# A change to a kernel

A Trainium2 kernel in raw Bass. Each change is traced through the code before it is run; then its result is given, and at the end why.

## The inputs

The reference program's inputs, by name, type and shape:

~~~text
L0_attn_hidden_states: float32 [8, 256, 512]
L0_attn_w_in: float32 [1284, 512]
L0_attn_conv_w: float32 [768, 4]
L0_attn_conv_b: float32 [768]
L0_attn_A_log: float32 [4]
L0_attn_D: float32 [4]
L0_attn_dt_bias: float32 [4]
L0_attn_w_out: float32 [512, 512]
L0_attn_ln1_w: float32 [512]
L0_attn_ln2_w: float32 [512]
L0_attn_gate_w: float32 [1792, 512]
L0_attn_up_w: float32 [1792, 512]
L0_attn_down_w: float32 [512, 1792]
L0_ffn_W_up: float32 [512, 512]
L0_ffn_gate_w: float32 [4, 512]
L0_ffn_expert_bias: float32 [4]
L0_ffn_lora_A: float32 [4, 8, 512]
L0_ffn_lora_B: float32 [4, 512, 8]
~~~

## The kernel

This version passes the check below. Parts that the changes do not touch are left out, as marked.

~~~python
from contextlib import ExitStack
import concourse.bass as bass
from concourse import mybir
F32 = mybir.dt.float32
F16 = mybir.dt.float16
BF16 = mybir.dt.bfloat16
I32 = mybir.dt.int32
ALU = mybir.AluOpType
ACT = mybir.ActivationFunctionType
AX = mybir.AxisListType
P = 128
D = 512
KB = D // P
SEQ = 256
TILES = SEQ // P
GROUPS = 8
H = 4
TAPS = 4
FBLK = 14
XBC = 6
E = 4
# ... lines 22 to 29 stand in the diff
S_LATE = S_MIX + 3 * (FBLK - EARLY)
S_LIN = 52
UNITS = S_LIN + KB
SLOTS = UNITS + SHIFT
# ... lines 34 to 51 left out
    def __init__(self, eng, sem, per, wait=None):
        self.eng, self.sem, self.per, self.wait = eng, sem, per, wait or eng.wait_ge
    def group(self, g):
        self.g, self.k = g, 0
    def __call__(self, ins, wait=True):
# ... lines 57 to 60 left out
    def close(self):
        assert self.k == self.per, (self.sem, self.k)
def build(nc, x, w_in, w_dt, w_out, w_gate, w_up, w_down, w_lin, w_gl, lora_b, cols, rows, ln_rows, out):
# ... lines 64 to 66 left out
    with ctx:
        def sb(name, shape, dt=F32):
            return ctx.enter_context(nc.sbuf_tensor(name, shape, dt))
# ... lines 70 to 72 left out
        def sem(name):
            if name not in made:
                made[name] = ctx.enter_context(nc.semaphore(name))
            return made[name]
        W = sb("weights", [P, SLOTS, 512])
        wo = sb("w_out_t", [P, KB, 512])
        Wh = W[:].bitcast(F16).rearrange("p u (s n) -> p u s n", s=2)
        dt_raw = sb("dt_raw", [P, KB, H])[:]
        dt_w = sb("dt_w", [P, 2, KB, H], F16)
        gl_w = sb("gl_w", [P, 2, KB, E + E * R], F16)
# ... lines 83 to 93 left out
        ones = sb("ones", [P, P])
# ... lines 95 to 101 stand in the diff
        h01 = sb("h01", [P, TILES, D])
        hn = sb("hn", [P, TILES, D])
        ht = sb("ht", [P, 2, KB, SEQ], F16)
        pad = sb("conv_pad", [P, XBC, TAPS - 1 + SEQ])
        xbc = sb("xbc", [P, XBC, SEQ])
        sz = sb("silu_z", [P, H, SEQ])
        tok = sb("tok", [P, 3, P])
# ... lines 109 to 111 left out
        dts = sb("dts", [P, 6, TILES, H])
        a_t = sb("a_t", [P, TILES, H])
        ra = sb("ra", [P, TILES, H, P])
        dec = sb("dec", [P, TILES, H, P])
        w0 = sb("w0", [P, H])
        tdt = hn[:].rearrange("p t (h q) -> p t h q", h=H)
        xw = hn[:, 0].rearrange("p (h q) -> p h q", h=H)
        ce = hn[:, 1].rearrange("p (h q) -> p h q", h=H)
        y = sb("y", [P, H, SEQ])
        ss = sb("sumsq", [P, 2, TILES])
        h2t = sb("h2t", [P, 2, KB, SEQ], F16)
# ... lines 123 to 128 stand in the diff
        h3t = sb("h3t", [P, 2, KB, SEQ], F16)
        gl_raw = h3t[:, 1].rearrange("p k q -> p (k q)").bitcast(F32)[:, 0:KB * (E + E * R)]\
# ... lines 131 to 148 left out
        GU = [ps("gu0"), ps("gu1")]
        ACC = [ps("acc0"), ps("acc1")]
        WA = [ps("wa0"), ps("wa1"), ps("wa2")]
        WC = ps("wc")
        T_IN, T_GATE, T_UP, T_DOWN, T_LIN = range(5)
# ... lines 154 to 169 stand in the diff
        def pieces_of(t):
# ... lines 171 to 221 stand in the diff
            return GU[0] if alone(g) and b == 1 else WC
        def u_bank(g, j):
            return ACC[j] if alone(g) else WC
        split_d, split_p, small_split = sem("split_d"), sem("split_p"), sem("small_split")
        s_piece = [sem(f"piece{n}_loaded") for n in range(len(PIECES))]
        wo_loaded = sem("wo_loaded")
        small_loaded, lora_loaded = sem("small_loaded"), sem("lora_loaded")
        x_loaded, xc_loaded, stored = sem("x_loaded"), sem("xc_loaded"), sem("stored")
        masks_made = sem("masks_made")
        def prev(g, per, k, eng, s):
            if not (isinstance(g, int) and g == 0):
# ... lines 233 to 239 stand in the diff
                step(i + 1, i, i - 1)
            step(None, GROUPS - 1, GROUPS - 2)
            step(None, None, GROUPS - 1)
        @block.sync
        def _(sp):
# ... lines 245 to 277 left out
        def _(pool):
# ... lines 279 to 282 left out
            nc.gpsimd.memset(pad[:, :, 0:TAPS - 1], 0.0).then_inc(masks_made, 1)
            nc.gpsimd.memset(c_half[:, 0:2], -0.5).then_inc(masks_made, 1)
            nc.gpsimd.memset(c_half[:, 2:4], -1.0).then_inc(masks_made, 1)
            pool.wait_ge(masks_made, 7)
            nc.gpsimd.affine_select(out=ident[:], in_=ident[:], compare_op=ALU.not_equal, fill=1.0, base=0,
                                    pattern=[[-1, P]], channel_multiplier=1).then_inc(masks_made, 1)
            nc.gpsimd.affine_select(out=tri[:], in_=tri[:], compare_op=ALU.is_ge, fill=0.0, base=0,
                                    pattern=[[1, P]], channel_multiplier=-1).then_inc(masks_made, 1)
            nc.gpsimd.affine_select(out=below[:], in_=below[:], compare_op=ALU.is_gt, fill=0.0, base=0,
                                    pattern=[[-1, P]], channel_multiplier=1).then_inc(masks_made, 1)
            pool.wait_ge(masks_made, 10)
# ... lines 294 to 315 stand in the diff
                chain(nc.gpsimd.tensor_scalar(dst, var, factor, shift, ALU.mult, ALU.add))
                nc.gpsimd.tensor_tensor(dst, dst, c_half[:, 0:TILES], ALU.pow).then_inc(ready, 1)
            def a_norm(g):
                wait_apart(sem("stats_a_ready"), g + 1)
                inv_std(chain_a, s_a[:, 1], mv_a[:, :, 1], 1.0 + EPS, EPS * EPS, sem("rstd2_a_ready"))
                inv_std(chain_a, s_a[:, 0], mv_a[:, :, 1], 1.0, EPS, sem("rstd_a_ready"))
            def a_scan_in(g):
# ... lines 323 to 329 left out
            def a_tdt(g):
                for j in range(TILES):
                    nc.gpsimd.tensor_tensor(tdt[:, j], tri[:].unsqueeze(1).broadcast_to([P, H, P]),
                                            dts[:, 4, j].unsqueeze(2).broadcast_to([P, H, P]), ALU.mult)\
                        .then_inc(sem("tdt_ready"), 1)
            def a_xd(g):
                prev(g, 2, 2, pool, sem("o_ps_ready"))
                wait_apart(sem("xbc_ready"), g * 3 + 1)
                for h in range(H):
                    nc.gpsimd.tensor_scalar(y[:, h], xbc[:, 0], rowt[:, 4 + h:5 + h], None, ALU.mult)\
                        .then_inc(sem("xd_ready"), 1)
            def a_xw(g):
# ... lines 342 to 353 stand in the diff
                inv_std(chain_a, ss[:, 1], ss[:, 0], 1.0 / D, EPS, sem("rms_ready"))
# ... lines 355 to 363 left out
            def step(a, b, c):
                if a is not None:
                    chain_a.group(a)
                if c is not None:
# ... lines 368 to 393 stand in the diff
                if a is not None:
                    a_ce(a)
# ... lines 396 to 398 left out
                if a is not None:
                    a_rms(a)
                    chain_a.close()
# ... lines 402 to 407 stand in the diff
            chain_a = Chain(eng, sem("act_a"), 2)
# ... lines 409 to 430 stand in the diff
                    prev(g, 2, 2, eng, sem("z_ps_ready"))
                    nc.scalar.activation(ht[:, 0, 2 * b:2 * b + 2].rearrange("p k s -> p (k s)"),
                                         WA[b][:], ACT.Copy).then_inc(sem("ht_hi"), 1)
            XB_BANK = [2, 0, 1]
            def a_conv(g, b):
# ... lines 436 to 439 left out
                    prev(g, 2, 2, eng, sem("att_ps_ready"))
                    prev(g, 1, 1, eng, sem("ce_ready"))
                    prev(g, 4, 4, eng, sem("xd_ready"))
                for m in range(2):
                    c = 2 * b + m
                    nc.scalar.activation(xbc[:, c], src[:, m * SEQ:(m + 1) * SEQ], ACT.Identity,
                                         bias=conv_b[:, c:c + 1],
                                         scale=cw[:, c * TAPS + TAPS - 1:c * TAPS + TAPS])\
                        .then_inc(sem("tap_ready"), 1)
                nc.scalar.activation(pad[:, 2 * b:2 * b + 2, TAPS - 1:],
                                     src[:].rearrange("p (m s) -> p m s", m=2), ACT.Copy)\
                    .then_inc(sem("pad_ready"), 1)
            def a_silu(g, b):
                eng.wait_ge(sem("conv_ready"), g * XBC + 2 * b + 2)
                nc.scalar.activation(xbc[:, 2 * b:2 * b + 2], xbc[:, 2 * b:2 * b + 2], ACT.Silu)\
                    .then_inc(sem("xbc_ready"), 1)
# ... lines 456 to 462 stand in the diff
                chain_a(nc.scalar.activation(dts[:, 1], dts[:, 0], ACT.Abs))
                chain_a(nc.scalar.activation(dts[:, 2], dts[:, 1], ACT.Exp, scale=-1.0))
                nc.scalar.activation(dts[:, 3], dts[:, 2], ACT.Ln, bias=1.0).then_inc(sem("log_ready"), 1)
            def a_tok(g):
                eng.wait_ge(sem("tok_ps_ready"), g + 1)
                prev(g, 2, 2, eng, sem("y_ps_ready"))
                nc.scalar.activation(tok[:].rearrange("p m s -> p (m s)"), WA[2][:, 0:3 * P], ACT.Copy)\
                    .then_inc(sem("tok_ready"), 1)
            def a_exp(g, n):
# ... lines 472 to 485 stand in the diff
                if j == 0:
                    prev(g, 2, 2, eng, sem("h2t_ps_ready"))
                nc.scalar.activation(hn[:, j], h01[:, j], ACT.Square, accum_out=ss[:, 0, j:j + 1])\
                    .then_inc(sem("sumsq_ready"), 1)
            def a_t2(g):
                for b in range(2):
                    eng.wait_ge(sem("h2t_ps_ready"), g * 2 + b + 1)
                    prev(g, FBLK, FBLK, eng, sem("gu_ready"))
                    nc.scalar.activation(h2t[:, 0, 2 * b:2 * b + 2].rearrange("p k s -> p (k s)"),
                                         WA[1 + b][:], ACT.Copy).then_inc(sem("h2t_hi"), 1)
# ... lines 496 to 522 left out
            def c_u(g, j):
                eng.wait_ge(sem("u_ps_ready"), g * 2 + j + 1)
                nc.scalar.activation(h3[:, j], u_bank(g, j)[:], ACT.Copy, scale=inv_lin).then_inc(sem("u_ready"), 1)
# ... lines 526 to 532 left out
                    8: lambda g: c_u(g, 0), 9: lambda g: c_u(g, 1)}
# ... lines 534 to 544 stand in the diff
                    if a is not None and f in A_AT:
                        A_AT[f](a)
                    if c is not None and f in C_AT:
# ... lines 548 to 553 stand in the diff
            setup = Chain(dve, sem("dve_setup"), 0)
            setup.group(0)
# ... lines 556 to 558 left out
            chain_a = Chain(dve, sem("dve_a"), 20, wait_apart)
            chain_c = Chain(dve, sem("dve_c"), 19, wait_apart)
            def ln_row(n):
# ... lines 562 to 571 left out
            def prep_norms(n):
# ... lines 573 to 575 left out
                nc.vector.tensor_tensor_reduce(
# ... lines 577 to 580 left out
                    .then_inc(sem("gram_read"), 1)
                dve.wait_ge(sem("gram_read"), m + 1)
            def small_max(raw, col):
                m = norms[:, col:col + 1]
                setup(nc.vector.tensor_reduce(m, raw, AX.XY, ALU.max, apply_absolute_value=True))
# ... lines 586 to 594 stand in the diff
                for t in range(t0, t1):
                    nc.vector.tensor_scalar(square[:, (t - t0) * P:(t - t0 + 1) * P], ident[:], big[:, t:t + 1],
# ... lines 597 to 603 stand in the diff
                setup(nc.vector.tensor_scalar(m, m, TINY_SQ, BF_SLACK, ALU.max, ALU.mult))
                setup(nc.vector.tensor_single_scalar(m.bitcast(I32), m.bitcast(I32), 24, ALU.logical_shift_right))
                setup(nc.vector.tensor_scalar(m.bitcast(I32), m.bitcast(I32), -1, EXP_TOP, ALU.mult, ALU.add))
# ... lines 607 to 612 stand in the diff
                    setup(nc.vector.tensor_scalar(cw[:], conv_w, inv_in, None, ALU.mult))
# ... lines 614 to 620 stand in the diff
                    setup(nc.vector.tensor_scalar(up_to_act, act_scale, inv_up, None, ALU.mult))
                if c == 2:
# ... lines 623 to 634 stand in the diff
                setup(nc.vector.tensor_tensor(lora_rest, lora_raw, lora_1[:], ALU.subtract))
                setup(nc.vector.tensor_copy(lora_2[0:n], lora_rest[0:n]))
                setup(nc.vector.tensor_tensor(lora_2[0:n], lora_rest[0:n], lora_2[0:n], ALU.subtract))
                setup(nc.vector.tensor_copy(lora_2[n:2 * n], lora_raw[n:2 * n]))
# ... lines 639 to 664 stand in the diff
                chain(nc.vector.bn_aggr(mv[:, 0], st[:, 0]), wait=False)
                nc.vector.bn_aggr(mv[:, 1], st[:, 1]).then_inc(done, 1)
            def a_stats(g):
                dve.wait_ge(x_loaded, g * 16 + 16)
                prev(g, 1, 1, dve, sem("rstd_a_ready"))
                stats(chain_a, xa, stats_a, mv_a, sem("stats_a_ready"))
            def a_center(g):
# ... lines 672 to 693 left out
                                            ALU.subtract).then_inc(sem("ht_ready"), 1)
            def a_conv(g, b):
                dve.wait_ge(sem("pad_ready"), g * 3 + b + 1)
# ... lines 697 to 709 left out
                        dve.wait_ge(sem("conv_part"), g * 6 + b * 2 + k + 1)
# ... lines 711 to 717 stand in the diff
                dve.wait_ge(sem("log_ready"), g + 1)
                v, e, log, t, s = dts[:, 0], dts[:, 2], dts[:, 3], dts[:, 1], dts[:, 5]
# ... lines 720 to 731 left out
            def flat(t):
                return t.rearrange("p h q -> p (h q)")
            def a_dec(g, j):
                dve.wait_ge(sem("exp_ready"), g * 3 + j + 1)
# ... lines 736 to 742 left out
            def a_att(g, j):
                dve.wait_ge(sem("att_ps_ready"), g * 2 + j + 1)
                nc.vector.tensor_tensor(flat(dec[:, j]), flat(dec[:, j]), WA[[2, 1][j]][:], ALU.mult)\
                    .then_inc(sem("attw_ready"), 1)
            def a_y(g, j):
                dve.wait_ge(sem("y_ps_ready"), g * 2 + j + 1)
                dve.wait_ge(sem("xd_ready"), g * 4 + 4)
                dve.wait_ge(sem("sz_ready"), g * 2 + 2)
# ... lines 751 to 755 left out
            def a_h1(g, j):
                dve.wait_ge(sem("o_ps_ready"), g * 2 + j + 1)
                nc.vector.tensor_tensor(h01[:, j], WA[[2, 0][j]][:], h01[:, j], ALU.add)\
                    .then_inc(sem("h1_ready"), 1)
            def a_h2(g, j):
                dve.wait_ge(sem("rms_ready"), g + 1)
                nc.vector.scalar_tensor_tensor(hn[:, j], h01[:, j], ss[:, 1, j:j + 1], lnt[:, 1],
                                               ALU.mult, ALU.mult).then_inc(sem("h2_ready"), 1)
# ... lines 764 to 856 left out
            A_AT = {1: lambda g: a_t1(g), 2: lambda g: a_conv(g, 0), 3: lambda g: (a_conv(g, 1), a_dtv(g)),
# ... lines 858 to 860 left out
                    12: lambda g: (a_h2(g, 0), a_h2(g, 1))}
            C_AT = {1: lambda g: c_x1(g), 2: lambda g: c_stats2(g), 3: lambda g: c_h3(g), 4: lambda g: c_t3(g, 0),
# ... lines 863 to 885 stand in the diff
                    if f == 0:
                        if a is not None and not (isinstance(a, int) and a == 0):
# ... lines 888 to 898 left out
                if b is not None:
# ... lines 900 to 905 stand in the diff
            def mm(dst, left, right, start, stop):
                return nc.tensor.matmul(dst, left, right, start=start, stop=stop)
            PAIRS = [(0, 0), (0, 1), (1, 0)]
            def split_product(dst, lefts, rights, start=True, stop=True):
                todo = [(lf[a], rt[b]) for lf, rt in zip(lefts, rights) for a, b in PAIRS]
                for n, (lf, rt) in enumerate(todo):
                    last = mm(dst, lf, rt, start and n == 0, stop and n == len(todo) - 1)
                return last
            def weight(u, k):
                return [Wh[:, u, s, k * P:(k + 1) * P] for s in range(2)]
            def tokens(t, k, j=None):
                q = slice(0, SEQ) if j is None else slice(j * P, j * P + P)
                return [t[:, s, k, q] for s in range(2)]
            def transposed(src, bank, b, ready):
                for k in range(2):
                    for j in range(TILES):
# ... lines 922 to 939 stand in the diff
                        last = mm(gram_bank(n)[:, (u - a) * P:(u - a + 1) * P], v, v, k == 0, k == KB - 1)
                last.then_inc(sem("gram_ready"), 1)
            def spread(c):
                t0, t1 = CHAINS[c]
                pe.wait_ge(sem("diag_ready"), t1)
                mm(WC[:, 0:(t1 - t0) * P], ones[:], square[:, 0:(t1 - t0) * P], True, True)\
                    .then_inc(sem("spread_ready"), 1)
            def a_t1(g):
# ... lines 948 to 953 left out
            def channels(g, units, bank, ready):
                for m, u in enumerate(units):
                    if isinstance(g, int) and g == 0:
                        wait_split(pe, [u])
                    last = split_product(bank[:, m * SEQ:(m + 1) * SEQ], [weight(u, k) for k in range(KB)],
                                         [tokens(ht, k) for k in range(KB)])
                last.then_inc(ready, 1)
            def a_in(g, b):
                pe.wait_ge(sem("ht_ready"), g * 2 + 2)
                if b == 0:
# ... lines 964 to 979 stand in the diff
                for n, (c, j) in enumerate([(0, 0), (0, 1), (1, 0)]):
                    last = nc.tensor.transpose(WA[2][:, n * P:(n + 1) * P], xbc[:, c, j * P:(j + 1) * P], ident[:])
                last.then_inc(sem("tok_ps_ready"), 1)
            def flat(t):
# ... lines 984 to 990 stand in the diff
                mm(WA[[0, 1, 0][n]][:], (below if n < TILES else ones)[:], flat(ra[:, min(n, 1)]), True, True)\
                    .then_inc(sem("dec_ps_ready"), 1)
            def a_att(g, j):
                if j == 0:
                    pe.wait_ge(sem("tok_ready"), g + 1)
                    pe.wait_ge(sem("xbc_ready"), g * 3 + 3)
                else:
                    pe.wait_ge(sem("exp_ready"), g * 3 + 2)
                q = slice(j * P, j * P + P)
                mm(WA[[2, 1][j]][:], xbc[:, 1, q], xbc[:, 2:6, q], True, True)\
                    .then_inc(sem("att_ps_ready"), 1)
# ... lines 1002 to 1008 stand in the diff
                    mm(WA[0][:], tok[:, 0], flat(dec[:, 0]), True, True).then_inc(sem("y_ps_ready"), 1)
                else:
                    pe.wait_ge(sem("attw_ready"), g * 2 + 2)
                    pe.wait_ge(sem("state_ready"), g + 1)
# ... lines 1013 to 1019 stand in the diff
# ... lines 1020 to 1022 left out
                for k in range(KB):
                    last = mm(bank[:], y[:, k, j * P:(j + 1) * P], wo[:, k], k == 0, k == KB - 1)
                last.then_inc(sem("o_ps_ready"), 1)
            def a_t2(g):
# ... lines 1027 to 1109 left out
            A_AT = {1: lambda g: a_t1(g), 2: lambda g: a_in(g, 0), 3: lambda g: (a_in(g, 1), a_in(g, 2), a_dt(g)),
# ... lines 1111 to 1113 left out
                    10: lambda g: a_o(g, 0), 11: lambda g: a_o(g, 1), 13: lambda g: a_t2(g)}
# ... lines 1115 to 1129 stand in the diff
                        pe.wait_ge(sem("lora_split"), 2)
# ... lines 1131 to 1136 left out
                    if c is not None and f in C_AT:
# ... lines 1138 to 1143 stand in the diff
    return f % RING
# ... lines 1145 to 1182 left out
~~~

## The check

Each version is built for the chip and then run in the instruction-level simulator with its race detector on. The run must end, and the outputs must be finite and agree with the reference within bounds. A version can fail by a data race, a semaphore race, a deadlock, NaN or inf, wrong values, a read of memory that it has not written, or a refusal by the build. The simulator fills memory that was never written with NaN and refuses most reads of bytes that still belong to an earlier tile. The race detector takes semaphore waits and drains, with what follows from them, as order. Queue order serves between TensorE's matmuls and transposes, except in the row-tile case below; on another engine it does not order a compute instruction's write after an earlier compute instruction's read, whatever the distance. It also counts as data races, when nothing orders them, two engines on one PSUM bank and 32-partition quadrant, reads included; two matmuls from different row tiles of one tiling mode into one bank and quadrant; and two Pool instructions in which different Q7 cores both read or both write the same 16 partitions, the cores being counted from each operand's start partition. A wait on an engine's compute instruction covers its earlier compute instructions. Most reads of SBUF or PSUM bytes last written under another tensor's name are refused, padding included.

## Change 1, to the kernel above

~~~diff
--- before.py
+++ after.py
@@ -22,8 +22,8 @@
 R = 8
 EPS = 1e-5
 SHIFT = 4
-EARLY = 6
-AHEAD = 2
+EARLY = 3
+AHEAD = 1
 S_GU = 10
 S_DOWN = S_GU + 2 * EARLY
 S_MIX = S_DOWN + AHEAD
@@ -95,7 +95,7 @@
         sv = sb("scale_v", [P, 5])
         iv = sb("scale_inv", [P, 5])
         big = sb("biggest", [P, 5])
-        norms = sb("norms", [P, 20])
+        norms = sb("norms", [P, 21])
         bound = sb("bound", [P, 10])
         c_half = sb("minus_half", [P, 4])
         xa = sb("xa", [P, TILES, D])
@@ -123,6 +123,8 @@
         h1b = sb("h1b", [P, TILES, D])
         sg = sb("sg", [P, 2, SEQ])
         act = sb("act", [P, 4, 2, SEQ], F16)
+        first_xw, first_ce = [act[:, 2 * m:2 * m + 2].rearrange("p r s q -> p (r s q)").bitcast(F32)
+                              .rearrange("p (h q) -> p h q", h=H) for m in range(2)]
         mlp = W[:, UNITS:UNITS + TILES]
         x1 = W[:, UNITS + TILES:SLOTS]
         h3 = sb("h3", [P, TILES, D])
@@ -154,16 +156,16 @@
         inv_in, inv_gate, inv_up, inv_down_w, inv_lin = [iv[:, t:t + 1] for t in range(5)]
         inv_dt, inv_gl = inv_in, inv_lin
         CHAINS = [(T_IN, T_GATE), (T_GATE, T_DOWN), (T_DOWN, T_LIN + 1)]
-        NORM_COLS = [(0, 6), (6, 10), (10, 14), (14, 18), (18, 20)]
-        DT_COL, GL_COL = 5, 19
+        NORM_COLS = [(0, 6), (6, 10), (10, 14), (14, 19), (19, 21)]
+        DT_COL, GL_COL = 5, 20
         act_scale = bound[:, 0:1]
         up_to_act = bound[:, 1:2]
         inv_down = bound[:, 2:3]
         ln_scale = bound[:, 4:6]
-        FS = [(0, 4), (4, EARLY), (EARLY, 10), (10, FBLK)]
+        FS = [(0, EARLY), (EARLY, 7), (7, 11), (11, FBLK)]
         PIECES = [(T_IN, a, a + 2) for a in range(0, 10, 2)]
         PIECES += [(t, a, b) for a, b in FS for t in (T_GATE, T_UP)]
-        PIECES += [(T_DOWN, a, b) for a, b in ((0, AHEAD), (AHEAD, 6), (6, 10), (10, FBLK))]
+        PIECES += [(T_DOWN, a, b) for a, b in ((0, AHEAD), (AHEAD, 5), (5, 9), (9, 12), (12, FBLK))]
         PIECES += [(T_LIN, 0, KB)]
         SOURCE = {T_IN: w_in, T_GATE: w_gate, T_UP: w_up, T_DOWN: w_down, T_LIN: w_lin}
         SLOT = {T_IN: lambda u: u, T_GATE: s_gate, T_UP: s_up, T_DOWN: s_down, T_LIN: lambda k: S_LIN + k}
@@ -171,51 +173,42 @@
             return [n for n, p in enumerate(PIECES) if p[0] == t]
         def raw_of(n):
             t, a, b = PIECES[n]
-            first, step = SLOT[t](a) + SHIFT, SLOT[t](a + 1) - SLOT[t](a)
+            first, step = SLOT[t](a) + SHIFT, SLOT[t](a + 1) - SLOT[t](a) if b > a + 1 else 1
             return W[:, first:first + step * (b - a - 1) + 1:step]
         def norm_col(n):
             t = PIECES[n][0]
             return NORM_COLS[t][0] + pieces_of(t).index(n)
-        in_order = {}
-        def at(step, f, *jobs):
-            in_order.setdefault((step, f), []).extend(jobs)
-        def grams(t, *ns):
-            return [("gram", t, pieces_of(t)[n]) for n in ns]
-        def split(t, *us):
-            return ("split", t, [SLOT[t](u) for u in us])
-        at(0, 0, *grams(T_IN, 0, 1, 2))
-        at(0, 2, *grams(T_IN, 3, 4), ("diag", 0, None), ("scale", 0, None), split(T_IN, 0, 1, 2, 3, 4, 5))
-        at(0, 3, ("small", T_IN, None), split(T_IN, 6, 7, 8, 9))
-        at(0, 4, *grams(T_GATE, 0), *grams(T_UP, 0), *grams(T_GATE, 1), *grams(T_UP, 1))
-        at(0, 5, *grams(T_GATE, 2), *grams(T_UP, 2))
-        at(0, 6, *grams(T_GATE, 3), *grams(T_UP, 3), ("diag", 1, None), ("scale", 1, None))
-        for f in range(EARLY):
-            at(0, 6 + f, split(T_GATE, f), split(T_UP, f))
-        at(0, 11, *grams(T_DOWN, 0, 1, 2))
-        at(0, 12, *grams(T_DOWN, 3), *grams(T_LIN, 0), ("diag", 2, None))
-        at(0, 13, ("scale", 2, None), split(T_DOWN, 0, 1))
-        for f in range(FBLK - EARLY):
-            at(1, f, split(T_GATE, f + EARLY), split(T_UP, f + EARLY), split(T_DOWN, f + AHEAD))
-        at(1, 8, split(T_DOWN, 10, 11))
-        at(1, 9, split(T_DOWN, 12, 13))
-        at(1, 10, split(T_LIN, 0, 1))
-        at(1, 11, split(T_LIN, 2, 3))
-        at(1, 12, ("small", T_LIN, None))
-        at(1, 13, ("lora", None, None))
-        order = [u for key in sorted(in_order) for kind, _, us in in_order[key] if kind == "split" for u in us]
-        assert order == list(range(UNITS))
-        path = {u: "p" if 6 <= u < S_GU or u >= S_GU and u % 3 == 2 else "d" for u in order}
+        IN, GATE, UP, DOWN, LIN = [pieces_of(t) for t in range(5)]
+        def slots(t, *us):
+            return [SLOT[t](u) for u in us]
+        later = {f: [(T_GATE, slots(T_GATE, f + EARLY)), (T_UP, slots(T_UP, f + EARLY)),
+                     (T_DOWN, slots(T_DOWN, f + AHEAD))] for f in range(FBLK - EARLY)}
+        later[11] = [(T_DOWN, slots(T_DOWN, 12, 13))]
+        later[12] = [(T_LIN, slots(T_LIN, 0, 1, 2, 3))]
+        order = list(range(UNITS))
+        path = {u: "p" if 6 <= u < S_GU or u in slots(T_UP, *range(1, FBLK)) else "d" for u in order}
+        by_pool = [u for u in order if path[u] == "p"]
         rank = {u: sum(path[v] == path[u] for v in order[:u]) for u in order}
-        gram_order = [n for key in sorted(in_order) for kind, _, n in in_order[key] if kind == "gram"]
-        assert sorted(gram_order) == list(range(len(PIECES)))
+        gram_order = IN + [n for m in range(4) for n in (GATE[m], UP[m])] + DOWN + LIN
         chain_of = {t: c for c, (a, b) in enumerate(CHAINS) for t in range(a, b)}
+        matrix_of = {SLOT[t](u): t for t, a, b in PIECES for u in range(a, b)}
         def wait_split(eng, units):
             for p, s in (("d", split_d), ("p", split_p)):
                 n = max([rank[u] + 1 for u in units if path[u] == p], default=0)
                 if n:
                     eng.wait_ge(s, n)
         def gram_bank(n):
-            return (GU + ACC)[gram_order.index(n) % 4]
+            return ACC[gram_order.index(n) % 2]
+        def head(g):
+            return isinstance(g, int) and g == 0
+        def z_bank(g, b):
+            return GU[b] if head(g) else WA[b]
+        def dt_bank(g):
+            return WC if head(g) else WA[2]
+        def xw_of(g):
+            return first_xw if head(g) else xw
+        def ce_of(g):
+            return first_ce if head(g) else ce
         def alone(g):
             return isinstance(g, int) and g == GROUPS - 1
         def h3t_bank(g, b):
@@ -233,7 +226,6 @@
                 eng.wait_ge(s, g * per - per + k)
         block = ctx.enter_context(nc.Block())
         def steps(eng, step):
-            step(0, None, None)
             step(1, 0, None)
             step(2, 1, 0)
             with eng.Fori(2, GROUPS - 1) as i:
@@ -294,22 +286,20 @@
             def wait_apart(s, value):
                 pool.wait_ge(s, value)
                 pool.sem_inc(sem("pool_waited"), 1)
-            def prepare(step, f):
-                for kind, t, what in in_order.get((step, f), []):
-                    units = [u for u in what if path[u] == "p"] if kind == "split" else []
-                    def lo(u):
-                        pool.wait_ge(sem("hi_done"), u + 1)
-                        nc.gpsimd.tensor_tensor(Wh[:, u, 1], W[:, u + SHIFT], Wh[:, u, 0], ALU.subtract)\
-                            .then_inc(split_p, 1)
-                    for m, u in enumerate(units):
-                        if m == 0:
-                            pool.wait_ge(sem("scale_ready"), chain_of[t] + 1)
-                        nc.gpsimd.tensor_scalar(W[:, u + SHIFT], W[:, u + SHIFT], sv[:, t:t + 1], None, ALU.mult)\
-                            .then_inc(sem("scaled_p"), 1)
-                        if m:
-                            lo(units[m - 1])
-                    if units:
-                        lo(units[-1])
+            def scaled(u):
+                t = matrix_of[u]
+                pool.wait_ge(sem("scale_ready"), chain_of[t] + 1)
+                nc.gpsimd.tensor_scalar(W[:, u + SHIFT], W[:, u + SHIFT], sv[:, t:t + 1], None, ALU.mult)\
+                    .then_inc(sem("scaled_p"), 1)
+            def rest(u):
+                pool.wait_ge(sem("hi_done"), u + 1)
+                nc.gpsimd.tensor_tensor(Wh[:, u, 1], W[:, u + SHIFT], Wh[:, u, 0], ALU.subtract)\
+                    .then_inc(split_p, 1)
+            def prepare(*fs):
+                for u in [u for f in fs for _, us in later.get(f, []) for u in us if path[u] == "p"]:
+                    if rank[u] + 1 < len(by_pool):
+                        scaled(by_pool[rank[u] + 1])
+                    rest(u)
             chain_a = Chain(pool, sem("pool_a"), 3, wait_apart)
             chain_c = Chain(pool, sem("pool_c"), 3, wait_apart)
             def inv_std(chain, dst, var, factor, shift, ready):
@@ -342,12 +332,14 @@
                 pool.wait_ge(sem("w0_ready"), g + 1)
                 pool.wait_ge(sem("tok_ready"), g + 1)
                 prev(g, 2, 2, pool, sem("y_ps_ready"))
-                nc.gpsimd.tensor_tensor(xw[:], tok[:, 0].unsqueeze(1).broadcast_to([P, H, P]),
+                nc.gpsimd.tensor_tensor(xw_of(g), tok[:, 0].unsqueeze(1).broadcast_to([P, H, P]),
                                         w0[:].unsqueeze(2).broadcast_to([P, H, P]), ALU.mult)\
                     .then_inc(sem("xw_ready"), 1)
             def a_ce(g):
                 pool.wait_ge(sem("exp_ready"), g * 3 + 3)
-                nc.gpsimd.tensor_tensor(ce[:], ce[:], xbc[:, 2:6, P:SEQ], ALU.mult)\
+                if head(g):
+                    pool.wait_ge(sem("xbc_ready"), g * 3 + 3)
+                nc.gpsimd.tensor_tensor(ce_of(g), ce_of(g), xbc[:, 2:6, P:SEQ], ALU.mult)\
                     .then_inc(sem("ce_ready"), 1)
             def a_rms(g):
                 wait_apart(sem("sumsq_ready"), g * 2 + 2)
@@ -368,26 +360,22 @@
                     chain_c.group(c)
                 if a is not None:
                     a_norm(a)
-                if isinstance(a, int) and a == 0:
-                    prepare(0, 0)
                 if c is not None:
                     norm_c(c, 1, 1.0)
                     norm_c(c, 2, ACT_SCALE)
                 if b is not None:
                     b_copy(b)
                 def prepare_at(*blocks):
-                    for f in blocks if isinstance(a, int) and a <= 1 else []:
-                        prepare(a, f)
-                if isinstance(a, int) and a == 1:
-                    prepare(1, 0)
-                prepare_at(1, 2, 3)
+                    if isinstance(a, int) and a == 1:
+                        prepare(*blocks)
+                prepare_at(0, 1, 2)
                 if a is not None:
                     a_xd(a)
-                prepare_at(4, 5)
+                prepare_at(3, 4)
                 if a is not None:
                     a_scan_in(a)
                     a_tdt(a)
-                prepare_at(6, 7)
+                prepare_at(5, 6, 7)
                 if a is not None:
                     a_xw(a)
                 prepare_at(8)
@@ -402,6 +390,31 @@
                 prepare_at(12, 13)
                 if c is not None:
                     chain_c.close()
+            def first():
+                chain_a.group(0)
+                a_norm(0)
+                scaled(6)
+                scaled(7)
+                rest(6)
+                scaled(8)
+                rest(7)
+                scaled(9)
+                rest(8)
+                rest(9)
+                a_scan_in(0)
+                a_tdt(0)
+                a_xd(0)
+                a_xw(0)
+                a_ce(0)
+                a_rms(0)
+                chain_a.close()
+                u1, u2 = slots(T_UP, 1, 2)
+                scaled(u1)
+                scaled(u2)
+                rest(u1)
+                scaled(by_pool[rank[u2] + 1])
+                rest(u2)
+            first()
             steps(pool, step)
         @block.scalar
         def _(eng):
@@ -409,22 +422,27 @@
             def prep_a():
                 eng.wait_ge(small_loaded, 64)
                 nc.scalar.activation(neg_a[:], rowt[:, 0:4], ACT.Exp).then_inc(sem("exp_a_log"), 1)
-            def prepare(step, f):
-                for kind, t, what in in_order.get((step, f), []):
-                    if kind == "small":
-                        raw, w = (dt_raw, dt_w) if t == T_IN else (gl_raw, gl_w)
-                        eng.wait_ge(sem("small_scaled"), 1 + (t == T_LIN))
-                        nc.scalar.activation(w[:, 0], raw, ACT.Copy).then_inc(sem("small_hi"), 1)
-                    for u in what if kind == "split" else []:
-                        if u >= SHIFT:
-                            wait_split(eng, [u - SHIFT])
-                        if path[u] == "p":
-                            eng.wait_ge(sem("scaled_p"), rank[u] + 1)
-                            nc.scalar.activation(Wh[:, u, 0], W[:, u + SHIFT], ACT.Copy).then_inc(sem("hi_done"), 1)
-                        else:
-                            eng.wait_ge(sem("scale_ready"), chain_of[t] + 1)
-                            nc.scalar.activation(Wh[:, u, 0], W[:, u + SHIFT], ACT.Copy, scale=sv[:, t:t + 1])\
-                                .then_inc(sem("hi_done"), 1)
+            def small_hi(t):
+                raw, w = (dt_raw, dt_w) if t == T_IN else (gl_raw, gl_w)
+                eng.wait_ge(sem("small_scaled"), 1 + (t == T_LIN))
+                nc.scalar.activation(w[:, 0], raw, ACT.Copy).then_inc(sem("small_hi"), 1)
+            def upper_halves(units):
+                for u in units:
+                    t = matrix_of[u]
+                    if u >= SHIFT:
+                        wait_split(eng, [u - SHIFT])
+                    if path[u] == "p":
+                        eng.wait_ge(sem("scaled_p"), rank[u] + 1)
+                        nc.scalar.activation(Wh[:, u, 0], W[:, u + SHIFT], ACT.Copy).then_inc(sem("hi_done"), 1)
+                    else:
+                        eng.wait_ge(sem("scale_ready"), chain_of[t] + 1)
+                        nc.scalar.activation(Wh[:, u, 0], W[:, u + SHIFT], ACT.Copy, scale=sv[:, t:t + 1])\
+                            .then_inc(sem("hi_done"), 1)
+            def prepare(f):
+                for t, units in later.get(f, []):
+                    upper_halves(units)
+                if f == 12:
+                    small_hi(T_LIN)
             def a_t1(g):
                 for b in range(2):
                     eng.wait_ge(sem("ht_ps_ready"), g * 2 + b + 1)
@@ -456,7 +474,7 @@
             def a_z(g, b):
                 eng.wait_ge(sem("z_ps_ready"), g * 2 + b + 1)
                 prev(g, 2, 2, eng, sem("y_ready"))
-                nc.scalar.activation(sz[:, 2 * b:2 * b + 2], WA[b][:].rearrange("p (m s) -> p m s", m=2),
+                nc.scalar.activation(sz[:, 2 * b:2 * b + 2], z_bank(g, b)[:].rearrange("p (m s) -> p m s", m=2),
                                      ACT.Silu, scale=inv_in).then_inc(sem("sz_ready"), 1)
             def a_dt(g):
                 eng.wait_ge(sem("dtv_ready"), g + 1)
@@ -472,14 +490,14 @@
                 eng.wait_ge(sem("dec_ps_ready"), g * 3 + n + 1)
                 if n == 0:
                     prev(g, 2, 2, eng, sem("y_ps_ready"))
-                if n == 2:
+                if n == 2 and not head(g):
                     eng.wait_ge(sem("decdt_ready"), g * 2 + 2)
-                dst = dec[:, n] if n < TILES else ce[:]
+                dst = dec[:, n] if n < TILES else ce_of(g)
                 nc.scalar.activation(dst.rearrange("p h q -> p (h q)"), WA[[0, 1, 0][n]][:], ACT.Exp)\
                     .then_inc(sem("exp_ready"), 1)
             def a_state(g):
                 eng.wait_ge(sem("st_ps_ready"), g + 1)
-                nc.scalar.activation(xw[:].rearrange("p h q -> p (h q)"), WA[2][:], ACT.Copy)\
+                nc.scalar.activation(xw_of(g).rearrange("p h q -> p (h q)"), WA[2][:], ACT.Copy)\
                     .then_inc(sem("state_ready"), 1)
             def a_sumsq(g, j):
                 eng.wait_ge(sem("h1_ready"), g * 2 + j + 1)
@@ -534,11 +552,9 @@
             def step(a, b, c):
                 if a is not None:
                     chain_a.group(a)
-                if isinstance(a, int) and a == 0:
-                    prep_a()
                 for f in range(FBLK):
-                    if isinstance(a, int) and a <= 1:
-                        prepare(a, f)
+                    if isinstance(a, int) and a == 1:
+                        prepare(f)
                     if b is not None:
                         b_silu(b, f)
                         b_hi(b, f)
@@ -548,6 +564,34 @@
                         C_AT[f](c)
                 if a is not None:
                     chain_a.close()
+            def first():
+                chain_a.group(0)
+                prep_a()
+                a_t1(0)
+                small_hi(T_IN)
+                upper_halves(range(0, 9))
+                a_conv(0, 0)
+                upper_halves([9])
+                a_dt(0)
+                a_silu(0, 0)
+                a_conv(0, 1)
+                a_conv(0, 2)
+                a_tok(0)
+                a_exp(0, 0)
+                a_exp(0, 1)
+                a_exp(0, 2)
+                a_silu(0, 1)
+                a_silu(0, 2)
+                a_z(0, 0)
+                a_z(0, 1)
+                a_state(0)
+                a_sumsq(0, 0)
+                a_sumsq(0, 1)
+                upper_halves(range(S_GU, S_GU + 3))
+                a_t2(0)
+                upper_halves(range(S_GU + 3, S_MIX))
+                chain_a.close()
+            first()
             steps(eng, step)
         @block.vector
         def _(dve):
@@ -586,9 +630,6 @@
                 setup(nc.vector.tensor_tensor(m, m, m, ALU.mult))
             def prep_diag(c):
                 t0, t1 = CHAINS[c]
-                if c == 2:
-                    dve.wait_ge(lora_loaded, 32)
-                    small_max(gl_raw, GL_COL)
                 for t in range(t0, t1):
                     a, b = NORM_COLS[t]
                     setup(nc.vector.tensor_reduce(big[:, t:t + 1], norms[:, a:b], AX.X, ALU.max))
@@ -597,7 +638,7 @@
                                             None, ALU.mult).then_inc(sem("diag_ready"), 1)
             def prep_scale(c):
                 t0, t1 = CHAINS[c]
-                m, s, r = big[:, t0:t1], sv[:, t0:t1], iv[:, t0:t1]
+                m, s = big[:, t0:t1], sv[:, t0:t1]
                 dve.wait_ge(sem("spread_ready"), c + 1)
                 setup(nc.vector.tensor_reduce(m, WC[:, 0:(t1 - t0) * P].rearrange("p (t n) -> p t n", n=P),
                                               AX.X, ALU.max))
@@ -607,6 +648,9 @@
                 nc.vector.tensor_single_scalar(s.bitcast(I32), m.bitcast(I32), 23, ALU.logical_shift_left)\
                     .then_inc(sem("scale_ready"), 1)
                 dve.wait_ge(sem("scale_ready"), c + 1)
+            def prep_inverse(c):
+                t0, t1 = CHAINS[c]
+                s, r = sv[:, t0:t1], iv[:, t0:t1]
                 setup(nc.vector.reciprocal(r, s))
                 if c == 0:
                     setup(nc.vector.tensor_scalar(r, r, inv_ln[0], None, ALU.mult))
@@ -614,7 +658,6 @@
                     dve.wait_ge(sem("exp_a_log"), 1)
                     setup(nc.vector.tensor_scalar(neg_a[:], neg_a[:], -1.0, None, ALU.mult))
                 if c == 1:
-                    ln_row(1)
                     setup(nc.vector.tensor_scalar(r, r, inv_ln[1], None, ALU.mult))
                     setup(nc.vector.tensor_scalar(act_scale, inv_gate, inv_up, 2.0 ** 45, ALU.mult, ALU.mult))
                     setup(nc.vector.reciprocal(act_scale, act_scale))
@@ -623,12 +666,14 @@
                     setup(nc.vector.tensor_scalar(inv_lin, inv_lin, 1.0 / ACT_SCALE, None, ALU.mult))
                     setup(nc.vector.reciprocal(inv_down, act_scale))
                     setup(nc.vector.tensor_scalar(inv_down, inv_down, inv_down_w, None, ALU.mult))
-            def prep_small(t):
+            def prep_small(t, part):
                 raw, w, n = (dt_raw, dt_w, 0) if t == T_IN else (gl_raw, gl_w, 1)
-                nc.vector.tensor_scalar(raw, raw, sv[:, t:t + 1], None, ALU.mult)\
-                    .then_inc(sem("small_scaled"), 1)
-                dve.wait_ge(sem("small_hi"), 1 + n)
-                nc.vector.tensor_tensor(w[:, 1], raw, w[:, 0], ALU.subtract).then_inc(small_split, 1)
+                if part == 0:
+                    nc.vector.tensor_scalar(raw, raw, sv[:, t:t + 1], None, ALU.mult)\
+                        .then_inc(sem("small_scaled"), 1)
+                else:
+                    dve.wait_ge(sem("small_hi"), 1 + n)
+                    nc.vector.tensor_tensor(w[:, 1], raw, w[:, 0], ALU.subtract).then_inc(small_split, 1)
             def prep_lora():
                 n = E * R
                 setup(nc.vector.tensor_copy(lora_1[:], lora_raw))
@@ -639,26 +684,21 @@
                 for m in (1, 3):
                     nc.vector.tensor_copy(lora_1[m * n:(m + 1) * n], lora_rest[m * n:(m + 1) * n])\
                         .then_inc(sem("lora_split"), 1)
-            def prep_split(t, units):
+            def lower_halves(units):
                 for u in units:
+                    t = matrix_of[u]
                     if path[u] == "d":
                         dve.wait_ge(sem("hi_done"), u + 1)
                         nc.vector.scalar_tensor_tensor(Wh[:, u, 1], W[:, u + SHIFT], sv[:, t:t + 1], Wh[:, u, 0],
                                                        ALU.mult, ALU.subtract).then_inc(split_d, 1)
-            def prepare(step, f):
-                for kind, t, what in in_order.get((step, f), []):
-                    if kind == "gram":
-                        prep_norms(what)
-                    elif kind == "diag":
-                        prep_diag(t)
-                    elif kind == "scale":
-                        prep_scale(t)
-                    elif kind == "small":
-                        prep_small(t)
-                    elif kind == "lora":
-                        prep_lora()
-                    else:
-                        prep_split(t, what)
+            def prepare(f):
+                for t, units in later.get(f, []):
+                    lower_halves(units)
+                if f == 12:
+                    prep_small(T_LIN, 0)
+                    prep_small(T_LIN, 1)
+                if f == 13:
+                    prep_lora()
             def stats(chain, src, st, mv, done):
                 for j in range(TILES):
                     chain(nc.vector.bn_stats(st[:, j], src[:, j]), wait=j == TILES - 1)
@@ -711,7 +751,7 @@
             def a_dtv(g):
                 dve.wait_ge(sem("dt_ps_ready"), g + 1)
                 nc.vector.scalar_tensor_tensor(
-                    dts[:, 0], WA[2][:, 0:TILES * H].rearrange("p (t h) -> p t h", h=H), inv_dt,
+                    dts[:, 0], dt_bank(g)[:, 0:TILES * H].rearrange("p (t h) -> p t h", h=H), inv_dt,
                     rowt[:, 8:12].unsqueeze(1).broadcast_to([P, TILES, H]), ALU.mult, ALU.add)\
                     .then_inc(sem("dtv_ready"), 1)
             def a_dt(g):
@@ -863,23 +903,14 @@
                     5: lambda g: c_t3(g, 1), 6: lambda g: c_route(g), 9: lambda g: c_stats3(g),
                     10: lambda g: c_out(g)}
             def step(a, b, c):
-                if isinstance(a, int) and a == 0:
-                    dve.wait_ge(masks_made, 10)
-                    chain_a.group(0)
-                    a_stats(0)
-                    dve.wait_ge(small_loaded, 64)
-                    ln_row(0)
-                    a_center(0)
-                    a_norm(0)
-                    small_max(dt_raw, DT_COL)
                 if c is not None:
                     chain_c.group(c)
                 if a is not None and not (isinstance(a, int) and a == 0):
                     chain_a.group(a)
                     a_stats(a)
                 for f in range(FBLK):
-                    if isinstance(a, int) and a <= 1:
-                        prepare(a, f)
+                    if isinstance(a, int) and a == 1:
+                        prepare(f)
                     if b is not None:
                         b_prod(b, f)
                         b_lo(b, f)
@@ -900,6 +931,62 @@
                     b_mlp(b)
                 if c is not None:
                     chain_c.close()
+            def norms_of(*ns):
+                for n in ns:
+                    prep_norms(n)
+            def first():
+                dve.wait_ge(masks_made, 10)
+                chain_a.group(0)
+                a_stats(0)
+                dve.wait_ge(small_loaded, 64)
+                ln_row(0)
+                a_center(0)
+                a_norm(0)
+                small_max(dt_raw, DT_COL)
+                norms_of(*IN[0:3])
+                a_t1(0)
+                norms_of(*IN[3:])
+                prep_diag(0)
+                prep_scale(0)
+                prep_small(T_IN, 0)
+                prep_inverse(0)
+                prep_small(T_IN, 1)
+                lower_halves(range(0, 6))
+                a_dtv(0)
+                a_conv(0, 0)
+                a_dt(0)
+                a_conv(0, 1)
+                a_conv(0, 2)
+                norms_of(GATE[0], UP[0])
+                a_dec(0, 0)
+                a_dec(0, 1)
+                a_att(0, 0)
+                a_att(0, 1)
+                norms_of(GATE[1], UP[1])
+                a_y(0, 0)
+                a_h0(0)
+                a_y(0, 1)
+                norms_of(GATE[2], UP[2])
+                ln_row(1)
+                a_h1(0, 0)
+                norms_of(GATE[3], UP[3])
+                prep_diag(1)
+                a_h1(0, 1)
+                prep_scale(1)
+                dve.wait_ge(lora_loaded, 32)
+                small_max(gl_raw, GL_COL)
+                norms_of(*DOWN, *LIN)
+                lower_halves(range(S_GU, S_GU + 3))
+                a_h2(0, 0)
+                a_h2(0, 1)
+                prep_diag(2)
+                prep_inverse(1)
+                a_t2(0)
+                prep_scale(2)
+                prep_inverse(2)
+                lower_halves(range(S_GU + 3, S_MIX))
+                chain_a.close()
+            first()
             steps(dve, step)
         @block.tensor
         def _(pe):
@@ -922,18 +1009,12 @@
                         last = nc.tensor.transpose(bank[:, k * SEQ + j * P:k * SEQ + (j + 1) * P],
                                                    src[:, j, (2 * b + k) * P:(2 * b + k + 1) * P], ident[:])
                 last.then_inc(ready, 1)
-            def prepare(step, f):
-                for kind, t, n in in_order.get((step, f), []):
-                    if kind == "gram":
-                        gram(n)
-                    if kind == "diag":
-                        spread(t)
             def gram(n):
                 t, a, b = PIECES[n]
                 m = gram_order.index(n)
                 pe.wait_ge(s_piece[n], 16)
-                if m >= 4:
-                    pe.wait_ge(sem("gram_read"), m - 3)
+                if m >= 2:
+                    pe.wait_ge(sem("gram_read"), m - 1)
                 for u in range(a, b):
                     for k in range(KB):
                         v = upper(W[:, SLOT[t](u) + SHIFT])[:, k * P:(k + 1) * P]
@@ -964,16 +1045,19 @@
                     prev(g, 2, 2, pe, sem("h2t_ready"))
                 channels(g, (2 * b, 2 * b + 1), WA[[2, 0, 1][b]], sem("xbc_ps_ready"))
             def a_dt(g):
-                pe.wait_ge(sem("pad_ready"), g * 3 + 1)
-                if isinstance(g, int) and g == 0:
+                if head(g):
+                    pe.wait_ge(sem("ht_ready"), 2)
                     pe.wait_ge(small_split, 1)
-                for j in range(TILES):
-                    last = split_product(WA[2][:, j * H:(j + 1) * H], [tokens(ht, k, j) for k in range(KB)],
+                else:
+                    pe.wait_ge(sem("pad_ready"), g * 3 + 1)
+                for j in range(TILES):
+                    last = split_product(dt_bank(g)[:, j * H:(j + 1) * H], [tokens(ht, k, j) for k in range(KB)],
                                          [[dt_w[:, s, k] for s in range(2)] for k in range(KB)])
                 last.then_inc(sem("dt_ps_ready"), 1)
             def a_z(g, b):
-                pe.wait_ge(sem("pad_ready"), g * 3 + 2 + b)
-                channels(g, (6 + 2 * b, 7 + 2 * b), WA[b], sem("z_ps_ready"))
+                if not head(g):
+                    pe.wait_ge(sem("pad_ready"), g * 3 + 2 + b)
+                channels(g, (6 + 2 * b, 7 + 2 * b), z_bank(g, b), sem("z_ps_ready"))
             def a_tok(g):
                 pe.wait_ge(sem("xbc_ready"), g * 3 + 1)
                 pe.wait_ge(sem("dtv_ready"), g + 1)
@@ -984,7 +1068,10 @@
                 return t.rearrange("p h q -> p (h q)")
             def a_dec(g, n):
                 if n < TILES:
-                    pe.wait_ge(sem("sz_ready"), g * 2 + n + 1)
+                    if head(g):
+                        pe.wait_ge(sem("pad_ready"), 2 + n)
+                    else:
+                        pe.wait_ge(sem("sz_ready"), g * 2 + n + 1)
                     pe.wait_ge(sem("ra_ready"), g * 2 + n + 1)
                 else:
                     pe.wait_ge(sem("exp_ready"), g * 3 + 1)
@@ -1002,7 +1089,7 @@
             def a_state(g):
                 pe.wait_ge(sem("attw_ready"), g * 2 + 1)
                 pe.wait_ge(sem("xw_ready"), g + 1)
-                mm(WA[2][:], tok[:, 2], flat(xw[:]), True, True).then_inc(sem("st_ps_ready"), 1)
+                mm(WA[2][:], tok[:, 2], flat(xw_of(g)), True, True).then_inc(sem("st_ps_ready"), 1)
             def a_y(g, j):
                 if j == 0:
                     pe.wait_ge(sem("exp_ready"), g * 3 + 3)
@@ -1013,7 +1100,7 @@
                     pe.wait_ge(sem("ce_ready"), g + 1)
                     mm(WA[1][:], tok[:, 1], flat(dec[:, 1]), True, False)
                     for h in range(H):
-                        last = mm(WA[1][:, h * P:(h + 1) * P], xw[:, h], ce[:, h], False, h == H - 1)
+                        last = mm(WA[1][:, h * P:(h + 1) * P], xw_of(g)[:, h], ce_of(g)[:, h], False, h == H - 1)
                     last.then_inc(sem("y_ps_ready"), 1)
             def a_o(g, j):
                 pe.wait_ge(sem("y_ready"), g * 2 + j + 1)
@@ -1115,15 +1202,9 @@
             C_AT = {4: lambda g: c_t3(g, 0), 5: lambda g: c_t3(g, 1), 6: lambda g: c_logits(g),
                     7: lambda g: c_zt(g), 8: lambda g: c_u(g, 0), 9: lambda g: c_u(g, 1)}
             def step(a, b, c):
-                if isinstance(a, int) and a == 0:
-                    pe.wait_ge(masks_made, 10)
                 for f in range(FBLK):
-                    if isinstance(a, int) and a <= 1:
-                        prepare(a, f)
                     if isinstance(b, int) and b == 0 and f == 0:
                         pe.wait_ge(sem("gram_read"), len(PIECES))
-                    if isinstance(a, int) and a == 0 and f == 10:
-                        pe.wait_ge(wo_loaded, 16)
                     if isinstance(c, int) and c == 0 and f == 4:
                         wait_split(pe, range(S_LIN, UNITS))
                         pe.wait_ge(small_split, 2)
@@ -1138,6 +1219,42 @@
                         C_AT[f](c)
                 if b is not None:
                     b_down(b, FBLK - 1)
+            def grams(*ns):
+                for n in ns:
+                    gram(n)
+            def first():
+                pe.wait_ge(masks_made, 10)
+                grams(*IN[0:3])
+                a_t1(0)
+                grams(*IN[3:])
+                spread(0)
+                a_dt(0)
+                a_in(0, 0)
+                a_in(0, 1)
+                a_in(0, 2)
+                grams(GATE[0], UP[0])
+                a_z(0, 0)
+                a_tok(0)
+                a_dec(0, 0)
+                a_dec(0, 1)
+                a_dec(0, 2)
+                a_z(0, 1)
+                a_att(0, 0)
+                a_att(0, 1)
+                grams(GATE[1], UP[1])
+                a_y(0, 0)
+                a_state(0)
+                grams(GATE[2], UP[2])
+                a_y(0, 1)
+                pe.wait_ge(wo_loaded, 16)
+                a_o(0, 0)
+                grams(GATE[3], UP[3])
+                spread(1)
+                a_o(0, 1)
+                grams(*DOWN, *LIN)
+                a_t2(0)
+                spread(2)
+            first()
             steps(pe, step)
 RING = 4
 def slot(f):
~~~

### Trace

1. Hunks in order.
- Constants: EARLY 6 to 3, AHEAD 2 to 1. This moves S_DOWN, S_MIX, S_LATE.
- `norms` goes from 20 to 21 columns.
- `first_xw`, `first_ce` are fp32 views of `act`.
- NORM_COLS, GL_COL, FS and the T_DOWN pieces are re-cut.
- `in_order` is replaced by `later`, `path`, `gram_order`. Grams use ACC only. `z_bank`, `dt_bank`, `xw_of`, `ce_of` are new.
- `step(0, None, None)` is removed. Each engine gets a `first()`.
- Pool: `scaled`/`rest`/`prepare` and views in `a_xw`, `a_ce`.
- Scalar: `upper_halves`, `small_hi`, `z_bank`. The `decdt_ready` wait is skipped at the head.
- Vector: `prep_inverse` split off, two-part `prep_small`, `dt_bank`, `first()`.
- Tensor: gram depth 2, new head waits in `a_dt`, `a_dec`, the `pad_ready` wait skipped at the head in `a_z`, views, `first()`.

2. Constants. S_GU = 10, S_DOWN = 16, S_MIX = 17, S_LATE = 17 + 3*11 = 50, S_LIN = 52, UNITS 56, SLOTS 60. Mix trips f = 0..10 take gate/up 3..13 and down 1..11. `later[11]` takes down 12, 13 in slots 50, 51, and `later[12]` the four T_LIN units. Every unit is covered.

3. Norm columns. Pieces number 5, 4, 4, 5, 1. With one extra each for dt and gl the ranges are 6, 4, 4, 5, 2, total 21. GL_COL = 20 lies in (19, 21). The one-unit piece (0, AHEAD) uses step 1 and slices one slot. All consistent.

4. Does a gram overwrite an unread bank? `gram_bank` is `ACC[m % 2]`. Gram m waits `gram_read` ≥ m-1, that is, norms m-2 have been read. The orders agree on PE and Vector: IN, then GATE/UP pairs, then DOWN, LIN. Closed.

5. WC is shared by `spread` and `dt_bank(0)`. `a_dt(0)` waits `small_split` 1. Vector issues that after `prep_scale(0)` reads WC, and a wait covers earlier instructions. `spread(1)` waits `diag_ready` 3, raised after `a_dtv(0)` on Vector. `spread(2)` waits 5, raised after `prep_scale(1)`. Closed.

6. GU holds z for group 0. Scalar reads it in `a_z`, raising `sz_ready`. Vector's `a_y` waits `sz_ready` 2 and comes before the last norms. PE waits `gram_read` = len(PIECES) before b = 0, f = 0. That orders the reuse.

7. WA banks at the head. `a_dec(0,0)` writes WA[0] after `pad_ready` 2, when Scalar has finished source WA[0]; n = 1 waits 3 for WA[1]; n = 2 waits `exp_ready` 1. `a_tok` writes WA[2] after `xbc_ready` 1. `a_att(0,0)` writes WA[2] after `tok_ready` 1. `a_att(0,1)` writes WA[1] after `exp_ready` 2. No bank is taken early.

8. The `act` views. Two ring slots hold 2*2*256 fp16 = 2048 bytes, which is 4*128 fp32: shapes agree. `first_ce` is written by Scalar's `a_exp(0,2)` before Pool reads it. `first_xw` is written by Pool before PE reads it. Group 0's `b_hi` comes behind `gu_ready` of a PE matmul later than `a_y(0,1)`. Closed.

9. Skipping `decdt_ready` for n = 2. `ce` in `hn[:, 1]` overlapped `tdt`; `first_ce` does not, so that write no longer needs it. `a_sumsq` writes `hn` after `h1_ready`, a Vector instruction later than `a_dec`. The overlap is safe. But `exp_ready` 3 formerly also carried Vector's `decdt` writes to whoever waited on it. Who relied on that?

10. The reader is `a_y(g, 0)`: `pe.wait_ge(sem("exp_ready"), g * 3 + 3)`, then `mm(WA[0][:], tok[:, 0], flat(dec[:, 0]), True, True)`. Line numbers are contiguous here (1002-1008 in the hunk, 1009 the matmul), so no other wait is hidden. The value it needs is the one after Vector's `a_att(0, 0)`, which runs `tensor_tensor(flat(dec[:, j]), flat(dec[:, j]), WA[2], ALU.mult)` and raises `attw_ready`. Is `attw_ready` 1 known to PE by then?

11. In PE `first()` the order is `a_att(0, 0)`, `a_att(0, 1)`, `grams(GATE[1], UP[1])`, `a_y(0, 0)`, `a_state(0)`. The wait `attw_ready` ≥ 1 stands in `a_state`, which is issued after `a_y(0, 0)`. `a_y`'s own wait `attw_ready` 2 is only for j = 1.

12. Indirect orders up to that point:
- Grams: IN takes 0-4, GATE[0] 5, UP[0] 6, GATE[1] 7, UP[1] 8. Gram 7 waits `gram_read` 6, gram 8 waits 7. Vector issues norms 5 and 6 in `norms_of(GATE[0], UP[0])`, ahead of `a_dec(0, 0)`. Reading 7 says nothing of `a_att`.
- `exp_ready` 3: Scalar's `a_exp(0, 2)` waits `dec_ps_ready` 3 only. Its neighbours before it are `a_tok`, `a_exp(0,0)`, `a_exp(0,1)`; none waits on Vector's `a_dec`.
- `xbc_ready` 3 follows `conv_ready` 6, from Vector's `a_conv`, ahead of `a_dec`.
- `split_d`/`split_p` for units 0-9 and `ra_ready` precede the dec matmuls.
- `s_piece` waits are load completions.

So nothing orders Vector's write of `dec[:, 0]` in `a_att(0, 0)` before PE's read of it in `a_y(0, 0)`. Vector even needs PE's `att_ps_ready` first, so both follow the same PE instruction. The Trainium skill's architecture overview states that engines run in parallel and synchronize only through semaphores. The race exists on every schedule, as a missing edge.

13. Could a hang come before it? `a_dt` needs `small_hi`, which follows only `a_t1`. Scalar's units 0-8 wait on lower halves 0-4, which Vector and Pool supply. Pool's `scaled(6)` needs `scale_ready` 1 only. `upper_halves([9])` follows `xbc_ps_ready`, whose units 0-3 are split. `hi_done` counts 0..16 in order. Vector's norms 9-12 wait on grams issued before it needs them. No cycle appears.

14. Weighing. Banks, columns, slots and views close. The unordered pair on `dec[:, 0]` is certain: PE's moving-operand read against Vector's in-place multiply in the first group. If the timing falls badly the values would be wrong too, but the detector should report the missing order first. The forecast is a data race.

Verdict before the run: it fails with a data race (chance of passing: 4 in 100).

### Result

The version failed with a data race.

~~~text
RaceCondition: Single-core race (core 0)
READ(dec) without proper synchronization with prior op WRITE(dec) which is DVE instruction #84, but this READ is only synchronized with DVE instructions through #80.
Prior Instruction I-1550 : DVE TensorTensor wait:S[att_ps_ready]>=1 out=[dt.float32@dec_set:[[1024, 128], [1, 512]]] in=[dt.float32@dec_set:[[1024, 128], [1, 512]], dt.float32@wa2_set:[[512, 128], [1, 512]]] op=AluOpType.mult  update:S[attw_ready]++1
Current Instruction I-3225 :  PE Matmult wait:S[exp_ready]>=3 out=[dt.float32@wa0_set:[[512, 128], [1, 512]]] in=[dt.float32@dec_set:[[1024, 128], [1, 512]], dt.float32@tok_set:[[384, 128], [1, 128]]] start_tensor_calc=True stop_tensor_calc=True tile_size=(128, 128) tile_position=(0, 0)  update:S[y_ps_ready]++1
~~~

## Trying a fix

Steps 10 to 12 found this: WRITE(dec), DVE #84, is `a_att(0, 0)` raising `attw_ready`; the READ is `a_y(0, 0)`, whose `exp_ready` 3 leaves PE at DVE #80. The repair supplies that missing wait inside `a_y`, keeping the new order in `first()`.

~~~diff
--- before.py
+++ after.py
@@ -1094,4 +1094,5 @@
                 if j == 0:
                     pe.wait_ge(sem("exp_ready"), g * 3 + 3)
+                    pe.wait_ge(sem("attw_ready"), g * 2 + 1)
                     mm(WA[0][:], tok[:, 0], flat(dec[:, 0]), True, True).then_inc(sem("y_ps_ready"), 1)
                 else:
~~~

The count `g * 2 + 1` is reached by `a_att(g, 0)` on Vector, so its write of `dec[:, 0]` precedes the matmul. No cycle forms at the head: that instruction needs `att_ps_ready` 1 and norms 5 and 6, whose PE producers are all issued before `a_y(0, 0)`. `a_y(0, 1)` already waits for 2. The remaining risk is a second fault behind this one, in left-out lines such as the scratch output of `prep_norms`. Chance of passing: 77 in 100.

The patched version passed the check.

The pass confirms that the one wait closes the reported pair and that no hang or further fault lay behind it in the simulator; the patched version was not run on a chip. It cures the fault. In groups after the first, the wait may repeat an order that left-out lines already give. It gives up only the freedom to issue `a_y(0, 0)` before Vector's multiply ends. Issuing `a_state(0)` before `a_y(0, 0)` in PE's `first()` is another place to mend, not run.

## Why change 1 failed

The rule is the Trainium skill's architecture overview: engines run in parallel and synchronize only through semaphores. The `j == 0` branch of `a_y` is unchanged by the diff. What ordered it in the passing kernel depends on lines left out: an earlier `attw_ready` wait, such as the one in `a_state`, would do it, and the `decdt_ready` wait would do it only if Vector then issued `a_att(g, 0)` before the instruction that raises the awaited count. A chip could read weights not yet or half multiplied, so it would be harmed on bad timing (not run).

The trace in hindsight. Steps 10 to 12 decided it, and they hold but for one support in step 12, below.

Step 13 has slips. "whose units 0-3 are split": `a_in(0, 0)` takes `(2 * b, 2 * b + 1)`, units 0 and 1. "`small_hi`, which follows only `a_t1`": it also follows `prep_a` and waits `small_scaled` 1. "`hi_done` counts 0..16": those are unit indices; the 17 units bring the count to 17. "lower halves 0-4, which Vector and Pool supply": units 0-4 are all on path `d`, so Vector alone supplies them. In step 1, "Each engine gets a `first()`" holds for the four compute engines; the diff gives sync none.

Step 12's "`split_d`/`split_p` for units 0-9 and `ra_ready` precede the dec matmuls" is not shown by PE's own split waits: units 8 and 9 are awaited in `a_z(0, 1)`, issued after `a_dec(0, 2)`. It holds if Pool's `a_scan_in(0)`, which follows `rest(9)`, raises `ra_ready`; those lines are left out.

None moves the finding. Step 9's decdt writes rest on left-out `a_dec` lines, step 2's slots on left-out `s_gate` and `s_down`. The patched version's pass settles the hang doubts of step 13 for the simulator.

To carry over. When a change reorders calls or drops a wait for one group, list for each cross-engine read the last write of those bytes and the semaphore that covers it. Check that a wait in the reader's queue before the read gives that order, either directly or through waits that other engines made first. A wait in a later call does not help.
